# A change to a kernel

A Trainium2 kernel in raw Bass. Each change is traced through the code before it is run; then its result is given, and at the end why.

## The inputs

From the reference program:

~~~python
kernel_name = 'mk_sandwich_d2_jaxref_r8_1a3faf'
~~~

The reference program's inputs, by name, type and shape:

~~~text
L0_attn_x: float32 [1, 2048, 128]
L0_attn_WQ: float32 [128, 128]
L0_attn_WK: float32 [128, 128]
L0_attn_WV: float32 [128, 128]
L0_attn_WO: float32 [128, 128]
L0_ffn_fast_b: float32 [16, 16]
L0_ffn_w_fc: float32 [512, 128]
L0_ffn_w_proj: float32 [128, 512]
L0_ffn_u: float32 [512, 16]
L0_ffn_v: float32 [16, 128]
L0_ffn_gate: float32 []
L1_attn_W_in: float32 [512, 128]
L1_attn_conv_w: float32 [256, 1, 4]
L1_attn_conv_b: float32 [256]
L1_attn_W_x: float32 [96, 256]
L1_attn_W_dt: float32 [256, 64]
L1_attn_b_dt: float32 [256]
L1_attn_A_log: float32 [256, 16]
L1_attn_D_param: float32 [256]
L1_attn_W_out: float32 [128, 256]
L1_ffn_W: float32 [128, 128]
L1_ffn_b: float32 [128]
L1_ffn_lora_down: float32 [4, 100]
L1_ffn_lora_up: float32 [50, 4]
L1_ffn_down_aux: float32 [100, 128]
L1_ffn_up_aux: float32 [128, 50]
~~~

## The kernel

This version passes the check below. Parts that the changes do not touch are left out, as marked.

~~~python
from contextlib import ExitStack
import numpy as np
import concourse.bass as bass
from concourse import mybir
ALU = mybir.AluOpType
ACT = mybir.ActivationFunctionType
AX = mybir.AxisListType
F32 = mybir.dt.float32
BF16 = mybir.dt.bfloat16
I32 = mybir.dt.int32
P = 128
S = 2048
D = 128
HEADS, DK = 16, 8
TILES = S // P
CW = 512
CHUNKS = S // CW
TPC = CW // P
# ... lines 19 to 23 left out
HALVES = DI // P
# ... lines 25 to 29 left out
SPLIT_Q = (0, 0, 1, 1, 0, 2)
SPLIT_K = (0, 1, 0, 1, 2, 0)
ROWS = ROUND * DK
HALF = 64
NORMS = 8
# ... lines 35 to 37 left out
PAIRS = GROUPS // 2
SUBS = 32 // CPG
def build(nc, a):
    ctx = ExitStack()
    with ctx:
        def sb(name, shape, dt=F32):
            return ctx.enter_context(nc.sbuf_tensor(name, shape, dt))
        def sem(name):
            return ctx.enter_context(nc.semaphore(name))
        banks = ctx.enter_context(nc.psum_tensor("bank", [P, 8, CW], F32))
        bank = [banks[:, i, :] for i in range(8)]
# ... lines 49 to 53 left out
        xn = sb("xn", [P, 2, TPC, D])
        xT = sb("xT", [P, 4 + S])
        xTc = [xT[:, 4 + CW * c:4 + CW * (c + 1)] for c in range(CHUNKS)]
        stats = sb("stats", [P, 2 * TILES, 6])
        moments = sb("moments", [P, NORMS * TILES, 2])
        lnvar = sb("lnvar", [P, NORMS * TILES])
        rstd = sb("rstd", [P, NORMS * TILES])
        nrm = sb("nrm", [P, 2, TPC, D])
# ... lines 62 to 79 left out
        sub = xT[:, 4:].rearrange("p (i e) -> p i e", e=D)
        xc = arena_q[:, 0:4096].rearrange("p (h t) -> p h t", h=2)
        sz = arena_q[:, 4096:8192].rearrange("p (h t) -> p h t", h=2)
# ... lines 83 to 85 left out
        NB, NH, NHC = 2, 2, 4
        bu_ring = [ring[:, i:i + 2, :] for i in (0, 2)]
        h_ring = [ring[:, i:i + 2, :] for i in (4, 6)]
        hc_ring = [ring[:, i:i + 2, :] for i in (8, 10, 12, 14)]
# ... lines 90 to 97 left out
        ident = sb("ident", [P, P])
# ... lines 99 to 101 left out
        squares = sb("squares", [P, 3 * TILES])
        ones = sb("ones", [P, P])
# ... lines 104 to 107 left out
        gather = sb("gather", [P, SUBS, 32])
# ... lines 109 to 125 left out
        w_l = probs[:, 1, 0, 0:D]
        b_l = sb("b_l", [1, D])
        l_down = sb("l_down", [LR, DDIM])
        l_up = sb("l_up", [UDIM, LR])
        d_aux = probs[0:DDIM, 1, 0, D:2 * D]
        u_aux = probs[:, 1, 0, 2 * D:2 * D + UDIM]
        tern_fc = attn[:, 0, :, :]
        tern_pj = attn[:, 1, :, :].rearrange("p i e -> p (i e)")
        tmp_w = nrm[:, :, :, :].rearrange("p a i e -> p a (i e)")
        scl = sb("scl", [P, 3, HT + 1])
        fcT = sb("fcT", [P, HIDDEN])
        pjT = sb("pjT", [P, HT, D])
        uT = probs[0:RANK, 1, 1, :]
        fbT = probs[0:RANK, 1, 2, 0:RANK]
        q1 = probs[0:RANK, 1, 2, D:2 * D]
# ... lines 141 to 145 left out
        woutT = sb("woutT", [P, HALVES, D])
# ... lines 147 to 151 left out
        uaT = probs[0:UDIM, 1, 2, 2 * D:3 * D]
        r1 = probs[0:LR, 1, 2, 3 * D:4 * D]
        r2 = probs[0:UDIM, 1, 3, 0:D]
        wlT = sb("wlT", [P, D])
# ... lines 156 to 158 left out
        y_a, y_b = probs[:, 0, 0:2, :], probs[:, 0, 2, :]
# ... lines 160 to 164 left out
        eps_col = sb("eps_col", [P, 1])
        h_last, h_next = sb("h_last", [P, 1]), sb("h_next", [P, 1])
        two_ones = float(np.array([0x3F803F80], np.uint32).view(np.float32)[0])
        def q_bank(c, m):
            return bank[(1 if c % 2 == 0 else 4) + m]
        def prep_bank(n):
            return bank[6 + n % 2]
        dxc_ps = banks[:, 0:2, :]
        y_ps = bank[6]
# ... lines 174 to 179 stand in the diff
            c, r = divmod(m, GROUPS)
            hf, r = divmod(r, GROUPS // HALVES)
            return c, hf, r % 4, r // 4
        bc_rows = nc.dram_tensor("bc_rows", (2 * NST, S), F32, kind="Internal").ap()
        scratch = nc.dram_tensor("split_parts", (2, 3, P, S), BF16, kind="Internal").ap()
        x_in = [sem(f"x_in{c}") for c in range(CHUNKS)]
        wqkv_in, weights_in = sem("wqkv_in"), sem("weights_in")
        N_WEIGHTS = 22
# ... lines 188 to 190 left out
        moments_of = [sem(f"moments{k}") for k in range(8)]
        lnvar_of = [sem(f"lnvar{k}") for k in range(8)]
        rstd_of = [sem(f"rstd{k}") for k in range(8)]
        dve_step = sem("dve_step")
        act_step = sem("act_step")
        xn_done = [sem(f"xn_done{k}") for k in range(4)]
        xT_ps = [sem(f"xT_ps{k}") for k in range(4)]
        xT_done = [sem(f"xT_done{k}") for k in range(4)]
# ... lines 199 to 210 left out
        x1_done, x2_done, x3_done, x4_done = (sem(f"x{i}_done") for i in range(1, 5))
        fc_ps, relu_done, relu2_done, pj_ps = sem("fc_ps"), sem("relu_done"), sem("relu2_done"), sem("pj_ps")
        pre_ps, silu_done = sem("pre_ps"), sem("silu_done")
        dtl_ps, dtl_done, bc_kept = sem("dtl_ps"), sem("dtl_done"), sem("bc_kept")
        bc_in = [sem(f"bc_in{c}") for c in range(CHUNKS)]
        dt_ps, sp_a_done, sp_exp, sp_ln, delta_done, dxc_done = (sem(n) for n in ("dt_ps", "sp_a_done", "sp_exp", "sp_ln", "delta_done", "dxc_done"))
        bt_ps, diag_done, bm_ps, bnd_b_done, bnd_abs, bnd_exp, bnd_done = (sem(n) for n in ("bt_ps", "diag_done", "bm_ps", "bnd_b_done", "bnd_abs", "bnd_exp", "bnd_done"))
        over_done, over_ps, flag_done = sem("over_done"), sem("over_ps"), sem("flag_done")
        delta_ps, dxc_in, decay_done, bu_done, h_done, hc_done, hc_used = (
            sem(n) for n in ("delta_ps", "dxc_in", "decay_done", "bu_done", "h_done", "hc_done", "hc_used"))
        y_done, yout_ps, fin_ps, stored = (sem(n) for n in ("y_done", "yout_ps", "fin_ps", "stored"))
        clip_done, carry_set, carry_done, y_sum, y_clip = (sem(n) for n in ("clip_done", "carry_set", "carry_done", "y_sum", "y_clip"))
        d_ready = sem("d_ready")
        eps_set = sem("eps_set")
        masked = sem("masked")
        w_stat, w_centred, x_centred = sem("w_stat"), sem("w_centred"), sem("x_centred")
        squared = {k: sem(f"squared{k}") for k in (5, 6, 7)}
        nrm_done, x_uncentred = sem("nrm_done"), sem("x_uncentred")
        unit = [(u // QUADS, u % QUADS) for u in range(UNITS)]
        pieces = [[(i, m, g) for g in range(c + 1) for i in range(TPC) for m in range(2)] for c, _ in unit]
        steps = [TPC * (c + 1) for c, _ in unit]
        piece_base = [sum(len(p) for p in pieces[:u]) for u in range(UNITS + 1)]
        step_base = [sum(steps[:u]) for u in range(UNITS + 1)]
        FIRST = 2
# ... lines 235 to 241 left out
        def piece_keys(v, p):
            i, _, g = pieces[v][p]
            return CW if g < unit[v][0] else P * (i + 1)
        def deal_pieces():
# ... lines 246 to 250 left out
            for c, n in zip([c for c, _ in unit], steps):
# ... lines 252 to 254 left out
            at, done = [], 0
            for s in range(STEPS):
                rate = max([(work[n] - work[done]) / (room[t] - room[s]) for t, n in due.items() if t > s] + [0])
                upto = done
                while upto < len(order) and (work[upto + 1] + work[upto]) / 2 - work[done] < rate * (room[s + 1] - room[s]):
                    upto += 1
                upto = max([upto] + [n for t, n in due.items() if t == s + 1])
                at.append(order[done:upto])
                done = upto
# ... lines 264 to 298 left out
        Y_AT, YOUT_AT, SQUARE5, NORM5, ADD5, SQUARE6, NORM6 = 2, 4, 4, 5, 5, 7, 8
        XT3_AT, TAKE3_AT, FIN_AT, SQUARE7, NORM7, ADD7 = 9, 9, 10, 11, 12, 12
        SUM_LAG = 3
        Q = CHUNKS * PAIRS
        block = ctx.enter_context(nc.Block())
        @block.sync
        def _(sp):
            xr = a["L0_attn_x"][0].rearrange("(i p) e -> p i e", p=P)
            for c in range(CHUNKS):
                sp.dma_start(x[:, TPC * c:TPC * (c + 1), :], xr[:, TPC * c:TPC * (c + 1), :]).then_inc(x_in[c], 16)
                if c == 0:
                    for n, w in enumerate(("WQ", "WK", "WV", "WO")):
                        sp.dma_start(w_qkvo[:, n, :], a[f"L0_attn_{w}"]).then_inc(wqkv_in, 16)
            d = lambda dst, src, **k: sp.dma_start(dst, src, **k).then_inc(weights_in, 16)
# ... lines 313 to 322 left out
            d(gate[0:RANK, :], a["L0_ffn_gate"].to_broadcast([RANK, 1]))
# ... lines 324 to 329 left out
            d(b_l[0:1, :], a["L1_ffn_b"].rearrange("(a o) -> a o", a=1))
# ... lines 331 to 334 left out
            def stack_q(c):
                for par in range(2):
                    for t in range(ROUND):
                        src = scratch[0, SPLIT_Q[t]].rearrange("(hp par d) t -> par d hp t", par=2, d=DK)[par]
                        row = HALF * par + DK * t
                        sp.dma_start(qs[row:row + DK, c % 2, :, :], src[:, :, CW * c:CW * (c + 1)]).then_inc(stacked[c], 16)
            def stack_k(c):
                for par in range(2):
                    for t in range(ROUND):
                        src = scratch[1, SPLIT_K[t]].rearrange("(hp par d) t -> par d hp t", par=2, d=DK)[par]
                        row = HALF * par + DK * t
                        sp.dma_start(ks[row:row + DK, :, CW * c:CW * (c + 1)],
                                     src[:, :, CW * c:CW * (c + 1)]).then_inc(stacked[c], 16)
            def store_parts(c):
                for m in range(2):
                    sp.wait_ge(parts_done, 2 * c + m + 1)
                    sp.dma_start(scratch[m, :, :, CW * c:CW * (c + 1)].rearrange("s p t -> p s t"),
                                 parts[:, c % 2, m, :, :]).then_inc(parts_stored[c], 16)
            store_parts(0)
            sp.wait_ge(parts_stored[0], 32)
            sp.wait_ge(pads, 2)
# ... lines 356 to 358 left out
            sp.wait_ge(parts_stored[1], 32)
            stack_q(1)
            stack_k(1)
            for u, (c, quad) in enumerate(unit):
                if u in (4, 6):
                    store_parts(u // 2)
                    sp.wait_ge(parts_stored[u // 2], 32)
                    stack_k(u // 2)
                for c2 in range(2, CHUNKS):
                    if u in next(t for t in turn_at[step_base[QUADS * (c2 - 1)]:] if t)[:1]:
                        sp.wait_ge(sT_ps, 4 * step_base[QUADS * (c2 - 1)])
                        stack_q(c2)
                sp.wait_ge(maxT_done, u + 1)
                for n in range(4):
                    row = HALF * (n % 2) + ROWS
                    sp.dma_start(qs[row:row + 3, c % 2, 2 * quad + n // 2, :],
                                 maxT[3 * n:3 * n + 3, u % 2, :]).then_inc(max_rows[u % 2], 16)
            for c in range(CHUNKS):
                t = slice(CW * c, CW * (c + 1))
                sp.wait_ge(dtl_done, c + 1)
                sp.dma_start(bc_rows[:, t], dtl[DTR:96, c % 2, :]).then_inc(bc_kept, 16)
                sp.wait_ge(bc_kept, 16 * (c + 1))
                for k, dst in enumerate((b_rep, c_rep)):
# ... lines 382 to 391 stand in the diff
                ins.then_inc(consts, 1)
                pool.wait_ge(consts, n)
            chained(nc.gpsimd.memset(ident[:], 1.0), 1)
            chained(nc.gpsimd.affine_select(out=ident[:], in_=ident[:], compare_op=ALU.is_equal, fill=0.0, base=0,
                                            pattern=[[-1, P]], channel_multiplier=1), 2)
            nc.gpsimd.memset(ones[:], 1.0).then_inc(consts, 1)
            nc.gpsimd.memset(xT[:, 0:4], 0.0).then_inc(consts, 1)
            nc.gpsimd.tensor_copy(ident_b[:], ident[:]).then_inc(consts, 1)
            nc.gpsimd.tensor_scalar(centre[:], ident[:], 1.0 / D, None, ALU.subtract).then_inc(consts, 1)
# ... lines 401 to 424 left out
            chained(nc.gpsimd.memset(gather[:], 1.0), 21)
            chained(nc.gpsimd.affine_select(out=gather[:], in_=gather[:], compare_op=ALU.is_ge, fill=0.0, base=0,
                                            pattern=[[P, SUBS], [-NST, 32]], channel_multiplier=1), 22)
            chained(nc.gpsimd.affine_select(out=gather[:], in_=gather[:], compare_op=ALU.is_ge, fill=0.0, base=NST - 1,
                                            pattern=[[-P, SUBS], [NST, 32]], channel_multiplier=-1), 23)
            for u, (c, quad) in enumerate(unit):
                if c and quad == 0:
                    pool.wait_ge(xn_done[0], CHUNKS)
                    for c2 in ((0,), (1,), (2, 3))[c - 1]:
                        for i in range(TPC * c2, TPC * (c2 + 1)):
                            ins = nc.gpsimd.tensor_scalar(x[:, i, :], x[:, i, :], moments[:, i, 0:1], None, ALU.subtract)
                        ins.then_inc(x_centred, 1)
                for j in range(TPC * c, steps[u]):
                    s_ = step_base[u] + j
                    q0 = P * (j - TPC * c)
                    for m in range(2):
                        pool.wait_ge(exp_done, 4 * s_ + 2 * m + 2)
                        now = probs[:, s_ % 3, 2 * m:2 * m + 2, q0:q0 + P]
                        nc.gpsimd.affine_select(out=now, in_=now, compare_op=ALU.is_ge, fill=0.0, base=0,
                                                pattern=[[0, 2], [1, P]], channel_multiplier=-1).then_inc(masked, 1)
            for k in range(ROUNDS):
                if in_round(k, 0):
                    for m in range(HT):
# ... lines 448 to 450 left out
                        nc.gpsimd.tensor_tensor(relu2[:, k % 2, m, :], relu[:, m, :], relu[:, m, :],
                                                ALU.mult).then_inc(relu2_done, 1)
            def clip_input(q):
                b = bu_ring[q % NB]
                pool.wait_ge(bu_done, q + 1)
# ... lines 456 to 458 left out
            for hf in range(HALVES):
                nc.gpsimd.tensor_scalar(d_diag[:, hf, :], ident[:, :], d_par[:, hf:hf + 1], None,
                                        ALU.mult).then_inc(d_ready, 1)
            def gate_y(c, hf):
                now = sz[:, hf, CW * c:CW * (c + 1)]
                n = 2 * c + hf + 1
                pool.wait_ge(y_sum, n)
                nc.gpsimd.tensor_scalar(y_a[:, hf, :], y_a[:, hf, :], 50.0, -50.0, ALU.min, ALU.max).then_inc(y_clip, 1)
                pool.wait_ge(y_clip, n)
                nc.gpsimd.tensor_tensor(now, y_a[:, hf, :], now, ALU.mult).then_inc(y_done, 1)
            def add_normed(c, n, done):
                xs = x[:, TPC * c:TPC * (c + 1), :]
                pool.wait_ge(nrm_done, n)
                nc.gpsimd.tensor_tensor(xs, xs, nrm[:, 0, :, :], ALU.add).then_inc(done, 1)
            def weigh_states(q):
                t = slice(CW * (q // PAIRS), CW * (q // PAIRS + 1))
                pool.wait_ge(h_done, 2 * (q + 1))
                if q >= NHC:
                    pool.wait_ge(hc_used, 2 * (q - NHC + 1))
                c_of_t = c_rep[:, t].rearrange("p (a t) -> p a t", a=1).to_broadcast([P, 2, CW])
                nc.gpsimd.tensor_tensor(hc_ring[q % NHC], h_ring[q % NH], c_of_t, ALU.mult).then_inc(hc_done, 1)
            clip_input(0)
            for q in range(Q):
# ... lines 482 to 484 left out
                if q + 1 < Q:
                    clip_input(q + 1)
                if q + 1 < Q:
                    weigh_states(q)
                if c and i == Y_AT:
                    gate_y(c - 1, 1)
                if i == Y_AT + PAIRS // HALVES:
                    gate_y(c, 0)
                if c and i == ADD5:
# ... lines 494 to 503 stand in the diff
            def transposed_chunk(k, c, src, dst):
                for i in range(TPC):
                    ins = tr(dst[:, P * i:P * (i + 1)], src[:, c % 2, i, :], ident[:, :])
                ins.then_inc(xT_ps[k], 1)
            def qkv(c):
                pe.wait_ge(xn_done[0], c + 1)
                if c:
                    pe.wait_ge(xT_done[0], c)
                transposed_chunk(0, c, xn, bank[0])
                pe.wait_ge(xT_done[0], c + 1)
# ... lines 514 to 519 left out
                mm(q_bank(c, 0), w_qkvo[:, 0, :], xTc[c], start=True, stop=True).then_inc(qkv_ps, 1)
                mm(q_bank(c, 1), w_qkvo[:, 1, :], xTc[c], start=True, stop=True).then_inc(qkv_ps, 1)
                for i in range(TPC):
                    ins = mm(bank[3][:, P * i:P * (i + 1)], xTc[c][:, P * i:P * (i + 1)], w_qkvo[:, 2, :],
                             start=(i == 0), stop=(i == TPC - 1), skip_group_check=True)
# ... lines 525 to 534 left out
            for m in range(HT):
                ins = tr(b0[0:RANK, P * m:P * (m + 1)], w_u[:, m, :], ident[:, :])
            ins.then_inc(prep_pe, 1)
            b1 = slot(1)
            tr(b1[0:RANK, 0:RANK], fb[:, :], ident[0:RANK, 0:RANK])
            tr(b1[0:DDIM, 32:32 + LR], l_down[:, :], ident[0:LR, 0:LR])
            tr(b1[0:LR, 64:64 + UDIM], l_up[:, :], ident[0:UDIM, 0:UDIM])
            tr(b1[:, 2 * P:2 * P + GROUPS], a_rows[:, :], ident[0:GROUPS, 0:GROUPS])
            mm(b1[0:UDIM, P:2 * P], u_aux[:, :], centre[:, :], start=True, stop=True).then_inc(prep_pe, 1)
            b2 = slot(2)
            for i in range(2):
                tr(b2[:, P * i:P * (i + 1)], w_in[:, 2 + i, :], ident[:, :])
            for i in range(2):
                ins = mm(b2[:, 2 * P + P * i:3 * P + P * i], w_out[:, P * i:P * (i + 1)], centre[:, :], start=False,
                         stop=(i == 1), skip_group_check=True)
            ins.then_inc(prep_pe, 1)
            b3 = slot(3)
            for i in range(2):
                tr(b3[:, P * i:P * i + 96], w_x[:, P * i:P * (i + 1)], ident[0:96, 0:96])
            for i in range(2):
                ins = tr(b3[0:DTR, 2 * P + P * i:3 * P + P * i], w_dt[:, i, :], ident[:, :])
# ... lines 556 to 575 left out
            mm(b7[0:LR, P:2 * P], ldT[:, :], d_aux[:, :], start=True, stop=True,
               skip_group_check=True).then_inc(prep_pe, 1)
            b8 = slot(8)
            pe.wait_ge(prep_act, 8)
            mm(b8[0:UDIM, 0:D], luT[:, :], r1[:, :], start=True, stop=True).then_inc(prep_pe, 1)
            b9 = slot(9)
            pe.wait_ge(prep_dve, 3)
            for m in range(HT):
                mm(b9[:, P * m:P * (m + 1)], tern_fc[:, m, :], ident[:, :], start=(m == 0), stop=False,
                   skip_group_check=True)
# ... lines 586 to 591 left out
            mm(b10[:, 0:D], r2[:, :], uaT[:, :], start=False, stop=True).then_inc(prep_pe, 1)
            pe.wait_ge(xT_done[0], CHUNKS)
# ... lines 594 to 641 left out
            def weigh(u, j, part):
# ... lines 643 to 653 left out
                for n in range(4):
                    ins = mm(pv_ps[32 * n:32 * n + 32, lo:hi], vaug[:, j, 4 * quad + n, :],
                             probs[:, s % 3, n, lo:hi], start=(j == 0 and part == 0),
                             stop=(j == steps[u] - 1 and part == 1), tile_position=(0, 32 * n),
                             skip_group_check=True)
# ... lines 659 to 713 left out
            def up_transpose(c):
                pe.wait_ge(xn_done[1], c + 1)
                transposed_chunk(1, c, xn, bank[0])
            def up(c):
                pe.wait_ge(xT_done[1], c + 1)
                for m in range(HT):
                    if HT * c + m >= 2:
                        pe.wait_ge(relu_done, HT * c + m - 1)
                    mm(bank[1 + m % 2], fcT[:, P * m:P * (m + 1)], xTc[c], start=True, stop=True).then_inc(fc_ps, 1)
# ... lines 723 to 731 left out
            def in_projection(c):
                pe.wait_ge(xT_done[2], c + 1)
# ... lines 734 to 741 left out
            def z_projection(c, hf):
                if c and hf == 0:
                    pe.wait_ge(diag_done, c)
                mm(bank[6 + hf], zT[:, P * hf:P * (hf + 1)], xTc[c], start=True, stop=True).then_inc(pre_ps, 1)
            def mamba_transpose(c):
                pe.wait_ge(xn_done[2], c + 1)
# ... lines 748 to 750 left out
            def x_projection(c):
                pe.wait_ge(silu_done, 4 * c + 2)
                pe.wait_ge(xT_done[1], min(c + 4, CHUNKS))
# ... lines 754 to 777 left out
            def spread(dst, src, m):
                c, hf, blk, sub = group_of(m)
                rows = slice(32 * blk, 32 * blk + 32)
                return mm(dst, sel[rows, sub, :], src[rows, hf, CW * c:CW * (c + 1)], start=True, stop=True,
                          tile_position=(32 * blk, 0))
# ... lines 783 to 787 left out
            def spread_dxc(q):
                if q:
                    pe.wait_ge(bu_done, q)
                for i in range(2):
                    spread(dxc_ps[:, i, :], dxc, 2 * q + i).then_inc(dxc_in, 1)
            def spread_both(q):
                if q >= 2:
                    pe.wait_ge(h_done, 2 * (q - 1))
                if q + 1 < Q:
                    pe.wait_ge(bu_done, q + 1)
# ... lines 798 to 800 left out
            def scan_banks_free():
                pe.wait_ge(consts, 23)
                pe.wait_ge(relu_done, HT * CHUNKS)
                pe.wait_ge(xT_done[2], CHUNKS)
# ... lines 805 to 809 left out
            def sum_states(q):
                if q % (PAIRS // HALVES) == 0 and q:
                    pe.wait_ge(y_sum, q // (PAIRS // HALVES))
                if q % (PAIRS // HALVES) == 0:
                    c, hf, _, _ = group_of(2 * q)
                    pe.wait_ge(d_ready, HALVES)
                    mm(y_ps, d_diag[:, hf, :], xc[:, hf, CW * c:CW * (c + 1)], start=True, stop=True)
                pe.wait_ge(hc_done, q + 2)
                for m in range(2 * q, 2 * q + 4):
                    _, _, blk, sub = group_of(m)
                    mm(y_ps[32 * blk:32 * blk + 32, :], gather[:, sub, :], hc_ring[m // 2 % NHC][:, m % 2, :],
                       start=False, stop=(sub == SUBS - 1), tile_position=(0, 32 * blk),
                       skip_group_check=True).then_inc(hc_used, 1)
            def out_projection(c):
                if c:
                    pe.wait_ge(nrm_done, 2 * c)
                for hf in range(HALVES):
                    pe.wait_ge(y_done, 2 * c + hf + 1)
                    for i in range(TPC):
                        t1 = CW * c + P * i
                        ins = mm(tail_ps[:, P * i:P * (i + 1)], sz[:, hf, t1:t1 + P], woutT[:, hf, :],
                                 start=(i == 0 and hf == 0), stop=(hf == HALVES - 1), skip_group_check=True)
                ins.then_inc(yout_ps, 1)
            def last_transpose(c):
                pe.wait_ge(xn_done[3], c + 1)
                transposed_chunk(3, c, xn, tail_ps)
            def last_linear(c):
                pe.wait_ge(xT_done[3], c + 1)
                mm(tail_ps, ones[0:1, :], b_l[:, :].rearrange("p (a e) -> p a e", a=1).to_broadcast([1, TPC, D]),
                   start=True, stop=True)
                for i in range(TPC):
                    ins = mm(tail_ps[:, P * i:P * (i + 1)], xTc[c][:, P * i:P * (i + 1)], wlT[:, :],
                             start=False, stop=True, skip_group_check=True)
                ins.then_inc(fin_ps, 1)
# ... lines 844 to 877 left out
            mm(tail_ps[0:1, 0:1], over[:, :], ones[:, 0:1], start=True, stop=True).then_inc(over_ps, 1)
            pe.wait_ge(flag_done, 1)
            pe.wait_ge(bnd_b_done, 2 * CHUNKS)
            for q in range(Q):
                c, i = divmod(q, PAIRS)
                if q + 1 < Q:
                    spread_both(q + 1)
                if q >= SUM_LAG and q % 2 == 1:
                    sum_states(q - SUM_LAG)
                if c and i == YOUT_AT:
                    out_projection(c - 1)
                if c and i == XT3_AT:
# ... lines 890 to 899 stand in the diff
            def ln_rstd(k, c):
                t = TILES * k + TPC * c
                act.wait_ge(moments_of[k], c + 1)
                f(lnvar[:, t:t + TPC], moments[:, t:t + TPC, 1], ACT.Ln, bias=eps_col[:, 0:1]).then_inc(lnvar_of[k], 1)
                act.wait_ge(lnvar_of[k], c + 1)
                f(rstd[:, t:t + TPC], lnvar[:, t:t + TPC], ACT.Exp, scale=-0.5).then_inc(rstd_of[k], 1)
            def take_xT(k, c, src):
                act.wait_ge(xT_ps[k], c + 1)
                f(xTc[c], src, ACT.Copy).then_inc(xT_done[k], 1)
            def square_tiles(k, c, tile_of):
                for i in range(TPC):
                    n = TILES * (k - 5) + TPC * c + i
                    ins = f(nrm[:, 1, i, :], tile_of(i), ACT.Square, accum_out=squares[:, n:n + 1])
                ins.then_inc(squared[k], 1)
            def tail_tile(i):
                return tail_ps[:, P * i:P * (i + 1)]
            def square_rstd(k, c):
                t = TILES * k + TPC * c
                n = TILES * (k - 5) + TPC * c
                act.wait_ge(squared[k], c + 1)
                f(lnvar[:, t:t + TPC], squares[:, n:n + TPC], ACT.Ln, bias=eps_col[:, 0:1],
                  scale=1.0 / D).then_inc(lnvar_of[k], 1)
                act.wait_ge(lnvar_of[k], c + 1)
                f(rstd[:, t:t + TPC], lnvar[:, t:t + TPC], ACT.Exp, scale=-0.5).then_inc(rstd_of[k], 1)
                act.wait_ge(rstd_of[k], c + 1)
            def finish_on_act(c, i):
                if i == SQUARE5:
                    act.wait_ge(yout_ps, c + 1)
# ... lines 928 to 935 stand in the diff
                        r = TILES * 5 + TPC * c + t
                        ins = f(nrm[:, 0, t, :], tail_tile(t), ACT.Copy, scale=rstd[:, r:r + 1])
                    ins.then_inc(nrm_done, 1)
                if i == SQUARE6:
                    act.wait_ge(x3_done, c + 1)
                    square_tiles(6, c, lambda t: x[:, TPC * c + t, :])
                if i == NORM6:
                    square_rstd(6, c)
                    if c >= 2:
                        act.wait_ge(xT_ps[3], c - 1)
                    for t in range(TPC):
                        r = TILES * 6 + TPC * c + t
                        ins = f(xn[:, c % 2, t, :], x[:, TPC * c + t, :], ACT.Copy, scale=rstd[:, r:r + 1])
                    ins.then_inc(xn_done[3], 1)
                if i == TAKE3_AT:
                    take_xT(3, c, tail_ps)
                if i == SQUARE7:
                    act.wait_ge(fin_ps, c + 1)
# ... lines 954 to 961 stand in the diff
                        ins = f(nrm[:, 0, t, :], tail_tile(t), ACT.Identity, scale=rstd[:, r:r + 1],
                                bias=moments[:, TPC * c + t, 0:1])
                    ins.then_inc(nrm_done, 1)
            nc.scalar.preload_act_table_set("natural_log_exp_and_others")
            act.wait_ge(eps_set, 1)
            for c in range(CHUNKS):
                ln_rstd(0, c)
            def take_qkv(c):
                take_xT(0, c, bank[0])
# ... lines 971 to 977 left out
                f(vaug[:, TPC * c:TPC * (c + 1), :, 0:DK],
                  bank[3].rearrange("p (i h d) -> p i h d", i=TPC, h=HEADS), ACT.Copy).then_inc(v_taken, 1)
# ... lines 980 to 989 left out
            f(neg_a[:, :, :], a_log[:, :, :], ACT.Exp).then_inc(act_step, 1)
# ... lines 991 to 995 left out
            f(neg_ag[:, :], b1[:, 2 * P:2 * P + GROUPS], ACT.Exp)
# ... lines 997 to 1002 left out
            took(f(woutT[:, :, :].rearrange("p h e -> p (h e)"), b2[:, 2 * P:4 * P], ACT.Copy))
# ... lines 1004 to 1017 left out
            f(q1[:, :], prep_bank(7)[0:RANK, 0:D], ACT.Copy, scale=gate[0:RANK, 0:1])
# ... lines 1019 to 1049 left out
            for u, (c, _) in enumerate(unit):
                for j in range(steps[u]):
                    s_ = step_base[u] + j
                    q0 = max(0, P * (j - TPC * c))
                    for n in range(4):
# ... lines 1055 to 1057 left out
                        f(probs[:, s_ % 3, n, q0:CW], st_bank[(4 * s_ + n) % 3][:, q0:CW],
                          ACT.Exp, scale=DK ** -0.5).then_inc(exp_done, 1)
# ... lines 1060 to 1069 left out
            for k in range(ROUNDS):
                if in_round(k, 0):
# ... lines 1072 to 1075 left out
                    for m in range(HT):
# ... lines 1077 to 1079 left out
                        f(relu[:, m, :], bank[1 + m % 2], ACT.Relu).then_inc(relu_done, 1)
# ... lines 1081 to 1091 left out
                if in_round(k, 3):
                    c = k - 3
                    for hf in range(HALVES):
# ... lines 1095 to 1098 left out
                        f(bnd_a[:, hf, :], delta[:, hf, CW * c:CW * (c + 1)], ACT.Exp,
                          scale=a_max[:, hf:hf + 1]).then_inc(bnd_exp, 1)
# ... lines 1101 to 1106 left out
                if in_round(k, 2):
                    c = k - 2
                    t = slice(CW * c, CW * (c + 1))
                    nc.scalar.preload_act_table_set("silu_and_others")
                    for hf in range(HALVES):
                        act.wait_ge(pre_ps, 4 * c + hf + 1)
                        f(xc[:, hf, t], bank[4 + hf], ACT.Silu, bias=conv_b[:, hf:hf + 1]).then_inc(silu_done, 1)
                    act.wait_ge(pre_ps, 4 * c + 3)
                    f(sz[:, 0, t], bank[6], ACT.Silu).then_inc(silu_done, 1)
# ... lines 1116 to 1120 left out
                    f(dtl[:, c % 2, :], bank[0][0:96, :], ACT.Copy).then_inc(dtl_done, 1)
                    act.wait_ge(pre_ps, 4 * c + 4)
                    f(sz[:, 1, t], bank[7], ACT.Silu).then_inc(silu_done, 1)
                    nc.scalar.preload_act_table_set("natural_log_exp_and_others")
                    for hf in range(HALVES):
                        act.wait_ge(sp_a_done, 2 * c + hf + 1)
                        f(sp_b[:, hf, :], sp_a[:, hf, :], ACT.Exp).then_inc(sp_exp, 1)
                    for hf in range(HALVES):
                        act.wait_ge(sp_exp, 2 * c + hf + 1)
                        f(sp_a[:, hf, :], sp_b[:, hf, :], ACT.Ln, bias=1.0).then_inc(sp_ln, 1)
            def decay(q):
                for m in (2 * q, 2 * q + 1):
                    c, hf, blk, sub = group_of(m)
                    g = GROUPS // HALVES * hf + SUBS * blk + sub
                    act.wait_ge(delta_ps, m + 1)
                    f(decay_bank(m), decay_bank(m), ACT.Exp, scale=neg_ag[:, g:g + 1]).then_inc(decay_done, 1)
            def keep_last(q):
# ... lines 1138 to 1141 left out
                f(carry[:, r:r + 2], h_ring[q % NH][:, :, CW - 1], ACT.Copy).then_inc(carry_done, 1)
            def take_y(c, hf):
                act.wait_ge(hc_used, GROUPS * c + GROUPS // HALVES * (hf + 1))
                if c:
                    act.wait_ge(y_done, 2 * c + hf - 1)
                f(y_a[:, hf, :], y_ps, ACT.Copy).then_inc(y_sum, 1)
            decay(0)
            for q in range(Q):
                c, i = divmod(q, PAIRS)
                if q + 1 < Q:
                    decay(q + 1)
                if c and i == Y_AT:
                    take_y(c - 1, 1)
                if i == Y_AT + PAIRS // HALVES:
                    take_y(c, 0)
                if c:
# ... lines 1158 to 1165 stand in the diff
            step = [0]
            def chained(ins):
                ins.then_inc(dve_step, 1)
                step[0] += 1
                dve.wait_ge(dve_step, step[0])
            def ln_stats(k, c, tile_of):
                t = TILES * k + TPC * c
                for i in range(TPC):
                    ins = v.bn_stats(stats[:, t % (2 * TILES) + i, :], tile_of(i))
                ins.then_inc(stats_of[k], 1)
                dve.wait_ge(stats_of[k], c + 1)
                for i in range(TPC):
                    ins = v.bn_aggr(moments[:, t + i, :], stats[:, t % (2 * TILES) + i, :])
                ins.then_inc(moments_of[k], 1)
            def normalised(k, c, tile_of, out):
                t = TILES * k + TPC * c
                dve.wait_ge(rstd_of[k], c + 1)
                for i in range(TPC):
                    ins = v.tensor_scalar(out[:, c % 2, i, :], tile_of(i), moments[:, t + i, 0:1],
                                          rstd[:, t + i:t + i + 1], ALU.subtract, ALU.mult)
# ... lines 1186 to 1192 left out
            def pre_norm(k, j, c):
                if c >= 2:
                    dve.wait_ge(xT_ps[j], c - 1)
                normalised(k, c, x_tile(c), attn if j == 2 else xn).then_inc(xn_done[j], 1)
            def post_norm(k, c, tile_of, done):
                t = TILES * k + TPC * c
                dve.wait_ge(rstd_of[k], c + 1)
                for i in range(TPC):
                    xs = x[:, TPC * c + i, :]
                    ins = v.scalar_tensor_tensor(xs, tile_of(i), rstd[:, t + i:t + i + 1], xs, ALU.mult, ALU.add)
                ins.then_inc(done, 1)
                dve.wait_ge(done, c + 1)
            v.memset(eps_col[:, :], EPS).then_inc(eps_set, 1)
# ... lines 1206 to 1263 left out
            def piece_max(w_, p):
                c, _ = unit[w_]
# ... lines 1266 to 1283 left out
            def take_heads(u):
# ... lines 1285 to 1290 left out
                v.tensor_tensor(attn[:, c % 2, :, 32 * quad:32 * quad + 32].rearrange("p i (n d) -> p i n d", n=4),
                                o[:, :, :, 0:DK],
                                rsum[:, u % 2, :, :].rearrange("p i (n a) -> p i n a", a=1).to_broadcast([P, TPC, 4, DK]),
                                ALU.mult).then_inc(attn_done, 1)
# ... lines 1295 to 1306 left out
            def centre_rows():
                v.bn_stats(w_stats[:, 0, :], w_qkvo[:, 3, :])
                v.bn_stats(w_stats[0:1, 1, :], b_l[:, :]).then_inc(w_stat, 1)
# ... lines 1310 to 1314 left out
                v.tensor_scalar(b_l[:, :], b_l[:, :], w_mean[0:1, 1, 0:1], None, ALU.subtract).then_inc(w_centred, 1)
# ... lines 1316 to 1334 left out
            def scan_input(q):
# ... lines 1336 to 1342 left out
                v.tensor_tensor(bu_ring[q % NB], dxc_ps, b_of_t, ALU.mult).then_inc(bu_done, 1)
# ... lines 1344 to 1357 left out
            def take_delta(c):
# ... lines 1359 to 1362 left out
                for hf in range(HALVES):
                    t = slice(CW * c, CW * (c + 1))
                    dve.wait_ge(delta_done, 2 * c + hf + 1)
                    v.tensor_tensor(dxc[:, hf, t], delta[:, hf, t], xc[:, hf, t], ALU.mult).then_inc(dxc_done, 1)
            def bound_input(c):
                dve.wait_ge(bm_ps, c + 1)
                for hf in range(HALVES):
                    dve.wait_ge(dxc_done, 2 * c + hf + 1)
                    v.tensor_tensor(bnd_b[:, hf, :], dxc[:, hf, CW * c:CW * (c + 1)], bmax_bank(c),
                                    ALU.mult).then_inc(bnd_b_done, 1)
            def bound_scan(c):
                dve.wait_ge(bnd_abs, 2 * c + HALVES)
                chained(v.tensor_scalar(bnd_h[:, :, :], bnd_h[:, :, :], 10.0, None, ALU.min))
                for hf in range(HALVES):
                    dve.wait_ge(bnd_exp, 2 * c + hf + 1)
                    ins = v.tensor_tensor_scan(bnd_b[:, hf, :], bnd_a[:, hf, :], bnd_h[:, hf, :],
                                               bnd_c[:, hf:hf + 1] if c else 0.0, ALU.mult, ALU.add)
# ... lines 1380 to 1383 left out
            for k in range(ROUNDS):
# ... lines 1385 to 1392 left out
                if in_round(k, 1):
                    dve.wait_ge(pj_ps, k)
                    ln_stats(3, k - 1, ps_tile(bank[3]))
                    post_norm(3, k - 1, ps_tile(bank[3]), x2_done)
# ... lines 1397 to 1412 left out
            v.tensor_copy(over_i[:, :], tail_ps[0:1, 0:1]).then_inc(flag_done, 1)
            dve.wait_ge(flag_done, 1)
            sure = dve.value_load(over_i[0:1, 0:1])
            def ready_for_scan(m):
                q = m // 2
                dve.wait_ge(clip_done, q + 1)
                dve.wait_ge(decay_done, m + 1)
                if q >= NH:
                    dve.wait_ge(hc_done, q - NH + 1)
# ... lines 1422 to 1447 stand in the diff
                    if 2 <= q + 1 < Q:
                        scan_input(q + 1)
                    for m in (2 * q, 2 * q + 1):
# ... lines 1451 to 1463 stand in the diff
            def clipped_scan(m):
                h, dec, bu = h_ring[m // 2 % NH][:, m % 2, :], decay_bank(m), bu_ring[m // 2 % NB][:, m % 2, :]
                dve.drain()
                v.tensor_copy(h_last[:, :], start_of(m))
                dve.drain()
                with dve.Fori(0, CW) as i:
                    v.scalar_tensor_tensor(h_next[:, :], dec[:, bass.ds(i, 1)], h_last[:, 0:1], bu[:, bass.ds(i, 1)],
                                           ALU.mult, ALU.add)
# ... lines 1472 to 1487 left out
def kernel(**inputs):
# ... lines 1489 to 1497 left out
    aps["out"] = nc.dram_tensor("out_x", (1, S, D), F32, kind="ExternalOutput").ap()
    build(nc, aps)
    return run(nc, [arrays], core_ids=[0]).results[0]["out_x"]
~~~

## The check

Each version is built for the chip and then run in the instruction-level simulator with its race detector on. The run must end, and the outputs must be finite and agree with the reference within bounds. A version can fail by a data race, a semaphore race, a deadlock, NaN or inf, wrong values, a read of memory that it has not written, or a refusal by the build. The simulator fills memory that was never written with NaN and refuses most reads of bytes that still belong to an earlier tile.

## Change 1, to the kernel above

~~~diff
--- before.py
+++ after.py
@@ -174,6 +174,9 @@
         tail_ps = bank[7]
         def bmax_bank(c):
             return bank[1] if c < CHUNKS - 1 else bank[6]
+        LAST, PART = CHUNKS - 1, TPC // 2
+        def part_tiles(g):
+            return [(i, TPC * LAST + i) for i in range(PART * g, PART * (g + 1))]
         def decay_bank(m):
             return bank[2 + m % 4]
         def group_of(m):
@@ -382,10 +385,14 @@
                     rows = bc_rows[NST * k:NST * (k + 1), t].rearrange("(a n) t -> a n t", a=1)
                     sp.dma_start(dst[:, t], rows.to_broadcast([CPG, NST, CW])).then_inc(bc_in[c], 16)
             outr = a["out"][0].rearrange("(i p) e -> p i e", p=P)
-            for c in range(CHUNKS):
+            for c in range(LAST):
                 sp.wait_ge(x4_done, c + 1)
                 sp.dma_start(outr[:, TPC * c:TPC * (c + 1), :], x[:, TPC * c:TPC * (c + 1), :]).then_inc(stored, 16)
-            sp.wait_ge(stored, 16 * CHUNKS)
+            for g in range(2):
+                t = TPC * LAST + PART * g
+                sp.wait_ge(x4_done, LAST + g + 1)
+                sp.dma_start(outr[:, t:t + PART, :], x[:, t:t + PART, :]).then_inc(stored, 16)
+            sp.wait_ge(stored, 16 * (LAST + 2))
         @block.gpsimd
         def _(pool):
             def chained(ins, n):
@@ -494,10 +501,11 @@
                     add_normed(c - 1, 2 * (c - 1) + 1, x3_done)
                 if c and i == ADD7:
                     add_normed(c - 1, 2 * (c - 1) + 2, x4_done)
-            pool.wait_ge(xn_done[3], CHUNKS)
-            for i in range(S // P - TPC, S // P):
-                ins = nc.gpsimd.tensor_scalar(x[:, i, :], x[:, i, :], moments[:, i, 0:1], None, ALU.add)
-            ins.then_inc(x_uncentred, 1)
+            for g in range(2):
+                pool.wait_ge(xn_done[3], LAST + g + 1)
+                for _, n in part_tiles(g):
+                    ins = nc.gpsimd.tensor_scalar(x[:, n, :], x[:, n, :], moments[:, n, 0:1], None, ALU.add)
+                ins.then_inc(x_uncentred, 1)
         @block.tensor
         def _(pe):
             mm, tr = pe.matmul, pe.transpose
@@ -890,10 +898,40 @@
                     last_transpose(c - 1)
                 if c and i == FIN_AT:
                     last_linear(c - 1)
-            sum_states(Q - 2)
-            out_projection(CHUNKS - 1)
-            last_transpose(CHUNKS - 1)
-            last_linear(CHUNKS - 1)
+            def last_sums(q):
+                pe.wait_ge(hc_done, q + 1)
+                for m in range(2 * q, 2 * q + 2):
+                    _, _, blk, sub = group_of(m)
+                    mm(y_ps[32 * blk:32 * blk + 32, :], gather[:, sub, :], hc_ring[m // 2 % NHC][:, m % 2, :],
+                       start=False, stop=True, tile_position=(0, 32 * blk),
+                       skip_group_check=True).then_inc(hc_used, 1)
+            def last_projection(hf, tiles):
+                for i, n in tiles:
+                    ins = mm(tail_ps[:, P * i:P * (i + 1)], sz[:, hf, P * n:P * (n + 1)], woutT[:, hf, :],
+                             start=(i == 0 and hf == 0), stop=(hf == HALVES - 1), skip_group_check=True)
+                return ins
+            last_sums(Q - 2)
+            last_sums(Q - 1)
+            pe.wait_ge(nrm_done, 2 * LAST)
+            pe.wait_ge(y_done, 2 * LAST + 1)
+            last_projection(0, part_tiles(0) + part_tiles(1))
+            pe.wait_ge(bu_done, Q)
+            mm(bank[1], ones[0:1, :], b_l[:, :].rearrange("p (a e) -> p a e", a=1).to_broadcast([1, TPC, D]),
+               start=True, stop=True)
+            for g in range(2):
+                pe.wait_ge(y_done, 2 * LAST + g + 2)
+                last_projection(1, part_tiles(g)).then_inc(yout_ps, 1)
+            for g in range(2):
+                pe.wait_ge(xn_done[3], LAST + g + 1)
+                for i, _ in part_tiles(g):
+                    ins = tr(bank[0][:, P * i:P * (i + 1)], xn[:, LAST % 2, i, :], ident[:, :])
+                ins.then_inc(xT_ps[3], 1)
+            for g in range(2):
+                pe.wait_ge(xT_done[3], LAST + g + 1)
+                for i, _ in part_tiles(g):
+                    ins = mm(bank[1][:, P * i:P * (i + 1)], xTc[LAST][:, P * i:P * (i + 1)], wlT[:, :],
+                             start=False, stop=True, skip_group_check=True)
+                ins.then_inc(fin_ps, 1)
         @block.scalar
         def _(act):
             f = nc.scalar.activation
@@ -928,8 +966,6 @@
                     square_tiles(5, c, tail_tile)
                 if i == NORM5:
                     square_rstd(5, c)
-                    if c == CHUNKS - 1:
-                        return
                     if c:
                         act.wait_ge(x4_done, c)
                     for t in range(TPC):
@@ -954,8 +990,6 @@
                     square_tiles(7, c, tail_tile)
                 if i == NORM7:
                     square_rstd(7, c)
-                    if c == CHUNKS - 1:
-                        return
                     act.wait_ge(x3_done, c + 1)
                     for t in range(TPC):
                         r = TILES * 7 + TPC * c + t
@@ -1158,8 +1192,27 @@
                     finish_on_act(c - 1, i)
                 if c < CHUNKS - 1:
                     keep_last(q)
-            for i in range(SQUARE5, NORM7 + 1):
-                finish_on_act(CHUNKS - 1, i)
+            def last_rstd(k, g, tile_of):
+                for i, n in part_tiles(g):
+                    s = TILES * (k - 5) + n
+                    ins = f(nrm[:, 1, i, :], tile_of(i, n), ACT.Square, accum_out=squares[:, s:s + 1])
+                ins.then_inc(squared[k], 1)
+                n = part_tiles(g)[0][1]
+                s, t = TILES * (k - 5) + n, TILES * k + n
+                act.wait_ge(squared[k], LAST + g + 1)
+                f(lnvar[:, t:t + PART], squares[:, s:s + PART], ACT.Ln, bias=eps_col[:, 0:1],
+                  scale=1.0 / D).then_inc(lnvar_of[k], 1)
+                act.wait_ge(lnvar_of[k], LAST + g + 1)
+                f(rstd[:, t:t + PART], lnvar[:, t:t + PART], ACT.Exp, scale=-0.5).then_inc(rstd_of[k], 1)
+            for g in range(2):
+                act.wait_ge(yout_ps, LAST + g + 1)
+                last_rstd(5, g, lambda i, n: tail_ps[:, P * i:P * (i + 1)])
+            for g in range(2):
+                act.wait_ge(x3_done, LAST + g + 1)
+                last_rstd(6, g, lambda i, n: x[:, n, :])
+            for g in range(2):
+                act.wait_ge(fin_ps, LAST + g + 1)
+                last_rstd(7, g, lambda i, n: bank[1][:, P * i:P * (i + 1)])
         @block.vector
         def _(dve):
             v = nc.vector
@@ -1422,26 +1475,45 @@
                     dve.wait_ge(carry_done, min(q - NH + 1, Q - PAIRS))
             def start_of(m):
                 return carry[:, m % GROUPS:m % GROUPS + 1]
-            def last_clip():
+            def last_gate():
                 dve.wait_ge(hc_used, GROUPS * CHUNKS)
-                v.tensor_scalar(y_b, y_ps, 50.0, -50.0, ALU.min, ALU.max).then_inc(y_clip, 1)
-            def last_gate():
-                now = sz[:, 1, CW * (CHUNKS - 1):]
-                dve.wait_ge(y_clip, 2 * CHUNKS)
-                v.tensor_tensor(now, y_b, now, ALU.mult).then_inc(y_done, 1)
+                for g in range(2):
+                    t = slice(CW // 2 * g, CW // 2 * (g + 1))
+                    now = sz[:, 1, CW * LAST + t.start:CW * LAST + t.stop]
+                    v.tensor_scalar(y_b[:, t], y_ps[:, t], 50.0, -50.0, ALU.min, ALU.max).then_inc(y_clip, 1)
+                    dve.wait_ge(y_clip, 2 * LAST + 1 + g + 1)
+                    v.tensor_tensor(now, y_b[:, t], now, ALU.mult).then_inc(y_done, 1)
             def last_weigh():
                 q = Q - 1
                 dve.wait_ge(h_done, 2 * Q)
                 dve.wait_ge(hc_used, 2 * (q - NHC + 1))
                 c_of_t = c_rep[:, S - CW:].rearrange("p (a t) -> p a t", a=1).to_broadcast([P, 2, CW])
                 v.tensor_tensor(hc_ring[q % NHC], h_ring[q % NH], c_of_t, ALU.mult).then_inc(hc_done, 1)
-            def last_add(k, done):
-                for i in range(TPC):
-                    n = TILES * k + S // P - TPC + i
-                    xs = x[:, S // P - TPC + i, :]
-                    ins = v.scalar_tensor_tensor(xs, tail_ps[:, P * i:P * (i + 1)], rstd[:, n:n + 1], xs,
+            def last_add(k, g, src, done):
+                for i, n in part_tiles(g):
+                    r = TILES * k + n
+                    ins = v.scalar_tensor_tensor(x[:, n, :], src[:, P * i:P * (i + 1)], rstd[:, r:r + 1], x[:, n, :],
                                                  ALU.mult, ALU.add)
                 ins.then_inc(done, 1)
+            def last_chunk():
+                last_gate()
+                for g in range(2):
+                    dve.wait_ge(rstd_of[5], LAST + g + 1)
+                    last_add(5, g, tail_ps, x3_done)
+                for g in range(2):
+                    dve.wait_ge(rstd_of[6], LAST + g + 1)
+                    for i, n in part_tiles(g):
+                        r = TILES * 6 + n
+                        ins = v.tensor_scalar(xn[:, LAST % 2, i, :], x[:, n, :], rstd[:, r:r + 1], None, ALU.mult)
+                    ins.then_inc(xn_done[3], 1)
+                for g in range(2):
+                    t = slice(CW // 2 * g, CW // 2 * (g + 1))
+                    dve.wait_ge(xT_ps[3], LAST + g + 1)
+                    v.tensor_copy(xTc[LAST][:, t], bank[0][:, t]).then_inc(xT_done[3], 1)
+                for g in range(2):
+                    dve.wait_ge(rstd_of[7], LAST + g + 1)
+                    dve.wait_ge(x_uncentred, g + 1)
+                    last_add(7, g, bank[1], x4_done)
             def steps_of_scan(scan):
                 for q in range(Q):
                     c, i = divmod(q, PAIRS)
@@ -1451,13 +1523,7 @@
                         ready_for_scan(m)
                         scan(m)
                 last_weigh()
-                last_clip()
-                last_gate()
-                dve.wait_ge(rstd_of[5], CHUNKS)
-                last_add(5, x3_done)
-                dve.wait_ge(rstd_of[7], CHUNKS)
-                dve.wait_ge(x_uncentred, 1)
-                last_add(7, x4_done)
+                last_chunk()
             def plain_scan(m):
                 v.tensor_tensor_scan(h_ring[m // 2 % NH][:, m % 2, :], decay_bank(m), bu_ring[m // 2 % NB][:, m % 2, :],
                                      start_of(m), ALU.mult, ALU.add).then_inc(h_done, 1)
~~~

### Trace

1. The hunks in order:
 - Adds `LAST = 3`, `PART = 2`, `part_tiles(g)`: (0,12),(1,13) and (2,14),(3,15).
 - Sync: the last store is split in two, with `x4_done` waits of 4 and 5 and `stored` up to 80.
 - Pool: un-centring is split in two, with `xn_done[3]` waits of 4 and 5 and two `x_uncentred` increments.
 - PE: `sum_states(Q - 2)` becomes `last_sums(Q - 2)` and `last_sums(Q - 1)`, with `hc_done` waits of Q-1 and Q. The projection is split by hf and halves into bank 7, the transposes go to bank 0, and the final linear goes to bank 1.
 - ACT: two early `return`s are removed, and `last_rstd` runs per half on banks 7 and 1 and on `x`.
 - DVE: `last_gate` runs in halves, `last_add` per half, and `last_chunk` takes over the xn scaling and the xT copy.

2. Store: can `x4_done` reach 4 from another source? Pool makes three increments (chunks 0 to 2), and DVE makes numbers 4 and 5. DVE waits `x_uncentred` ≥ 1 first. Pool issues that after `add_normed(2, ..., x4_done)`, and the Trainium skill's PSUM page calls the GpSimd queue strict FIFO. The GPSIMD page adds that its cores are not mutually ordered, but an instruction's increment needs all eight cores. Final `stored`: 3 + 2 DMAs = 80 = 16·(3+2). Agrees.

3. Un-centring: `xn_done[3]` gets 3 from ACT, then 2 from DVE. DVE scales xn only after `rstd_of[6]` reaches 4, and ACT issues that after its own chunk-2 NORM6, so values 4 and 5 are DVE's. For g=0, Pool rewrites tiles 12 and 13 after DVE's read of them; ACT's square read is before `rstd_of[6]`. Closed.

4. PE sums, coverage. Q = 4·PAIRS. The loop calls `sum_states(q - SUM_LAG)` at odd q, the last at q = Q-1, covering pairs Q-4 and Q-3. The new calls cover Q-2 and Q-1, two matmuls each. `hc_used` ends at 2Q = GROUPS·CHUNKS, as `last_gate` expects. `start=False` accumulates on the `d_diag` matmul. Coverage is right.

5. PE sums, wait. `sum_states(q)` used `pe.wait_ge(hc_done, q + 2)`; for Q-2 that was Q, the total. Now `last_sums(Q - 2)` does `pe.wait_ge(hc_done, q + 1)`, which is Q-1. Who increments `hc_done`?
 - Pool: `if q + 1 < Q: weigh_states(q)`, giving q = 0..Q-2, thus Q-1 increments.
 - DVE: `last_weigh()`, one increment, for q = Q-1.
 
 Is DVE's increment necessarily the last? `last_weigh` waits `h_done` ≥ 2Q, which DVE's own scans raise, and `hc_used` ≥ 2(Q-4), which speaks of pairs up to Q-5. Before the scan of pair Q-1, `ready_for_scan` waits `hc_done` ≥ (Q-1) - NH + 1 = Q-2, meaning Pool's pairs 0..Q-3. It also waits `clip_done` ≥ Q; Pool calls `clip_input(q + 1)` before `weigh_states(q)`, so clip Q-1 precedes weigh Q-2 on the queue and proves nothing about it. `decay_done` comes from ACT.

6. Run of the end. `hc_done` = Q-2 after Pool's weigh of Q-3. DVE scans Q-1 and issues `last_weigh`. Pool's weigh of Q-2 needs `h_done` ≥ 2(Q-1), which is met before DVE's final two scans. So Pool's Q-2 product and DVE's Q-1 product are concurrent, with no wait between them. If DVE finishes first, `hc_done` is Q-1 from Q-2 Pool increments plus DVE's one, and PE reads `hc_ring[(Q-2) % 4]` while Pool still writes it. Does anything earlier on PE force Pool's Q-2? PE's last loop sum waited `hc_done` ≥ (Q-4)+2 = Q-2. The other waits visible in the tail loop (`h_done`, `bu_done`, `y_sum` and others) do not name Pool's Q-2 product. Left-out lines 798–800 belong to `spread_both`, which at q = Q issues nothing since the last call is `spread_both(Q - 1)`, before DVE's scan of Q-2 completes Pool's input. So the wait at Q-1 can be met by two different sets of increments. The old wait on Q could not. This is a finding.

7. Projection and other counts. `nrm_done` ≥ 6: ACT chunks 0 to 2, twice each. `y_done` ≥ 7: Pool's seven gates; DVE's come after `hc_used` is complete, which needs `hc_done` = Q, hence Pool's weigh Q-2 after its gates. `y_clip`: Pool 7, DVE 8 and 9; waits 8 and 9. `xT_done[3]`: ACT 3, then DVE 4 and 5 behind `xT_ps[3]`. `squared`, `lnvar_of`, `rstd_of` reach 4 and 5 on ACT alone; `last_rstd` no longer waits on rstd, but DVE does.

8. Accumulation flags. Bank 7: the start at hf=0, i=0 clears the bank; the others overwrite and set bits; hf=1 adds. Bank 1: a bias over 512 columns with start, then adds. Bank 0: fp32 transposes clear bits only, data kept. `bu_done` ≥ Q frees banks 0 and 1.

9. Bank sharing between engines. After `yout_ps` = 4, ACT squares bank 7 columns 0–255, while PE, needing only `y_done` = 9, writes columns 256–511. Likewise DVE's `last_add(5, 0, ...)` may read bank 7 while ACT squares its second half; DVE copies half of bank 0 while PE transposes the other; ACT reads bank 1 while PE adds to its second half. The Trainium skill on PSUM says a different address in the same bank and quadrant still collides, reads against reads included. No wait closes these. Also a finding, reached later than step 6.

10. Operand legality: the DVE instructions with PSUM take one PSUM tensor each (`y_ps`, `tail_ps`, `bank[0]`, `bank[1]`), the other inputs being in SBUF; Pool touches SBUF only. `ones[0:1, :]` and centred `b_l` already feed `last_linear`. Closed.

11. Weighing. Values and counts work out on the intended order. The first fault met is the `hc_done` wait at Q-1, which a Pool or a DVE increment can satisfy; the bank overlaps come later in the tail. The forecast is a semaphore race, with a PSUM bank conflict as the second possibility.

Verdict before the run: it fails with a semaphore race (chance of passing: 12 in 100).

### Result

The version failed with a semaphore race.

~~~text
SemaphoreRace: DVE (I-12006) increments semaphore 226:hc_done from 63 to 64 and is not ordered after PE (I-6743)'s wait for it >= 63, which can be met by Pool (I-1050) (incremented it to 63) and also by this update: on hardware the wait may pass after either.
~~~

## Trying a fix

Steps 5 and 6 found this fault. The message's wait for `hc_done` >= 63 is PE's `last_sums(Q - 2)`; Pool's increment to 63 is its last weighing, DVE's 63 to 64 is `last_weigh`. DVE must wait for Pool's 63 before weighing, which keeps the early sum.

~~~diff
--- before.py
+++ after.py
@@ -1487,4 +1487,5 @@
                 q = Q - 1
                 dve.wait_ge(h_done, 2 * Q)
+                dve.wait_ge(hc_done, q)
                 dve.wait_ge(hc_used, 2 * (q - NHC + 1))
                 c_of_t = c_rep[:, S - CW:].rearrange("p (a t) -> p a t", a=1).to_broadcast([P, 2, CW])
~~~

With q = 63, DVE's increment is ordered after all 63 of Pool's, so PE's wait for 63 means Pool's last product. Pool's weighing of pair 62 needs only 126 scans and earlier sums, so no cycle arises. Both scan variants share `last_weigh`. The other mixed counts, `x3_done`, `x4_done`, `xn_done[3]`, `xT_done[3]`, `y_clip` and `y_done`, are already ordered. The main risk is step 9: engines sharing banks 7, 0 and 1 between halves. Chance of passing: 77 in 100.

The patched version failed with a data race.

~~~text
PsumBankConflict: PSUM bank conflict (core 0): Activation READ(bank) and the earlier PE WRITE(bank) both use PSUM bank 7, partitions 0-31, and nothing orders them: the earlier instruction is PE instruction #3967 and engine Activation is only synchronized with PE instructions through #3965. Two engines may not access one 2048-byte PSUM bank within the same 32-partition quadrant at the same time, reads included and whether or not their bytes overlap (here partitions 0-127 on PE and 0-127 on Activation): the bank is one single-ported RAM per partition and the hardware does not arbitrate. On trn2 the NEFF runs to completion and NRT reports TRAINIUM_NC_ERROR_TYPE_PSUM_COLLISION (NRT_EXEC_COMPLETED_WITH_ERR, code 1004), a colliding read can return corrupted data and a colliding Activation or DVE write is mostly dropped; measured for every pairing of a PE write, an Activation read or write and a DVE read or write in one block, clean across quadrants and across banks. Order the two with a semaphore wait, or put them on different banks. (neuron-cc's scheduler fences such pairs, in a pass conc
~~~

### A second try, on top of the first

The semaphore race is gone; a second fault that it hid, found in step 9, now shows. In bank 7, PE #3967 is not ordered before an Activation read, which is synchronized with PE only through #3965. The message is cut after this. `last_projection(1, part_tiles(g))` raises `yout_ps` after each half; Activation passes at `LAST + 1` and squares half 0 while PE may write half 1 into the same bank. Disjoint columns do not help. The same slip recurs: Activation's square of half 1 against `last_add(5, 0, ...)` in bank 7, `v.tensor_copy` against the second transposes in bank 0, and both square and add of the final linear in bank 1. Each half needs its own bank; waits would serialise the halves. Banks 2, 3 and 4 are free, since DVE's last `hc_done` increment follows every scan.

~~~diff
--- before.py
+++ after.py
@@ -178,4 +178,5 @@
         def part_tiles(g):
             return [(i, TPC * LAST + i) for i in range(PART * g, PART * (g + 1))]
+        yout_half, turn_half, fin_half = (tail_ps, bank[2]), (bank[0], bank[3]), (bank[1], bank[4])
         def decay_bank(m):
             return bank[2 + m % 4]
@@ -908,6 +909,6 @@
             def last_projection(hf, tiles):
                 for i, n in tiles:
-                    ins = mm(tail_ps[:, P * i:P * (i + 1)], sz[:, hf, P * n:P * (n + 1)], woutT[:, hf, :],
-                             start=(i == 0 and hf == 0), stop=(hf == HALVES - 1), skip_group_check=True)
+                    ins = mm(yout_half[i // PART][:, P * i:P * (i + 1)], sz[:, hf, P * n:P * (n + 1)], woutT[:, hf, :],
+                             start=(i % PART == 0 and hf == 0), stop=(hf == HALVES - 1), skip_group_check=True)
                 return ins
             last_sums(Q - 2)
@@ -917,6 +918,7 @@
             last_projection(0, part_tiles(0) + part_tiles(1))
             pe.wait_ge(bu_done, Q)
-            mm(bank[1], ones[0:1, :], b_l[:, :].rearrange("p (a e) -> p a e", a=1).to_broadcast([1, TPC, D]),
-               start=True, stop=True)
+            for dst in fin_half:
+                mm(dst, ones[0:1, :], b_l[:, :].rearrange("p (a e) -> p a e", a=1).to_broadcast([1, TPC, D]),
+                   start=True, stop=True)
             for g in range(2):
                 pe.wait_ge(y_done, 2 * LAST + g + 2)
@@ -925,10 +927,10 @@
                 pe.wait_ge(xn_done[3], LAST + g + 1)
                 for i, _ in part_tiles(g):
-                    ins = tr(bank[0][:, P * i:P * (i + 1)], xn[:, LAST % 2, i, :], ident[:, :])
+                    ins = tr(turn_half[g][:, P * i:P * (i + 1)], xn[:, LAST % 2, i, :], ident[:, :])
                 ins.then_inc(xT_ps[3], 1)
             for g in range(2):
                 pe.wait_ge(xT_done[3], LAST + g + 1)
                 for i, _ in part_tiles(g):
-                    ins = mm(bank[1][:, P * i:P * (i + 1)], xTc[LAST][:, P * i:P * (i + 1)], wlT[:, :],
+                    ins = mm(fin_half[g][:, P * i:P * (i + 1)], xTc[LAST][:, P * i:P * (i + 1)], wlT[:, :],
                              start=False, stop=True, skip_group_check=True)
                 ins.then_inc(fin_ps, 1)
@@ -1207,5 +1209,5 @@
             for g in range(2):
                 act.wait_ge(yout_ps, LAST + g + 1)
-                last_rstd(5, g, lambda i, n: tail_ps[:, P * i:P * (i + 1)])
+                last_rstd(5, g, lambda i, n: yout_half[g][:, P * i:P * (i + 1)])
             for g in range(2):
                 act.wait_ge(x3_done, LAST + g + 1)
@@ -1213,5 +1215,5 @@
             for g in range(2):
                 act.wait_ge(fin_ps, LAST + g + 1)
-                last_rstd(7, g, lambda i, n: bank[1][:, P * i:P * (i + 1)])
+                last_rstd(7, g, lambda i, n: fin_half[g][:, P * i:P * (i + 1)])
         @block.vector
         def _(dve):
@@ -1501,5 +1503,5 @@
                 for g in range(2):
                     dve.wait_ge(rstd_of[5], LAST + g + 1)
-                    last_add(5, g, tail_ps, x3_done)
+                    last_add(5, g, yout_half[g], x3_done)
                 for g in range(2):
                     dve.wait_ge(rstd_of[6], LAST + g + 1)
@@ -1511,9 +1513,9 @@
                     t = slice(CW // 2 * g, CW // 2 * (g + 1))
                     dve.wait_ge(xT_ps[3], LAST + g + 1)
-                    v.tensor_copy(xTc[LAST][:, t], bank[0][:, t]).then_inc(xT_done[3], 1)
+                    v.tensor_copy(xTc[LAST][:, t], turn_half[g][:, t]).then_inc(xT_done[3], 1)
                 for g in range(2):
                     dve.wait_ge(rstd_of[7], LAST + g + 1)
                     dve.wait_ge(x_uncentred, g + 1)
-                    last_add(7, g, bank[1], x4_done)
+                    last_add(7, g, fin_half[g], x4_done)
             def steps_of_scan(scan):
                 for q in range(Q):
~~~

Every half now has a bank that only its own ordered chain touches: PE, then Activation or DVE, behind a semaphore. The start flag falls on the first tile of each projection bank, and each final bank gets its own bias. Reusing banks 2, 3 and 4 rests on PE's wait for `hc_done` = Q, which follows the last scan and decay. A left-out user of those banks, or another hidden race in the tail, is the remaining risk. Chance of passing: 86 in 100.

The patched version passed the check.

The run confirms that no second bank conflict is reported; it was not run on a chip. The patches cure both faults, and the halves can still overlap. DVE's last weighing gives up its overlap with Pool's product of pair 62. No run tested the bank 0 and bank 1 hunks alone. The first try's "needs only 126 scans and earlier sums" leaves out Pool's queue, which holds that weighing behind `clip_input(63)` and its wait for `bu_done` >= 64. DVE raises that count in `scan_input(63)`, before the scans of pair 62, so this wait adds no cycle.

## Why change 1 failed

The rule behind the first message: a wait must not be one that different unordered updates can meet. The old `sum_states(Q - 2)` waited for the total, which needs both engines' increments. A chip can be harmed, because in the printed code nothing else holds PE back from the unfinished product (not run).

The second rule is that of the Trainium skill's PSUM page: two engines may not access one bank in the same quadrant at once, whichever columns they touch. Before the change, whole-chunk waits kept PE, Activation and DVE apart in the tail's banks.

The trace in hindsight. The forecast was right. Steps 5 and 6 decided the first result. Step 6 sets aside left-out lines of `spread_both` by argument. Step 8's statement about fp32 transposes and bits rests on no printed flag.

The first result left step 9 open; the run of the first patch bore it out for bank 7. No message reported banks 0 and 1, which step 9 also names; the patched version separates the halves there too.

To carry over. When one wait for a semaphore's full total is split into smaller waits, list every engine that increments it, and check that each partial count can be reached by only one set of increments, or that the remaining increments are ordered after the wait or after the increments that it counted. When work on one PSUM bank is split into halves, check that no two engines can be in the same 32-partition quadrant of that bank at once.
